# A change to a kernel

A Trainium2 kernel in raw Bass. Each change is traced through the code before it is run; then its result is given, and at the end why.

## The inputs

From the reference program:

~~~python
kernel_name = 'mk_gnn_resnorm_d4_gnn_r8_4d13f4'
~~~

The reference program's inputs, by name, type and shape:

~~~text
x: float32 [6250, 128]
src: int32 [100000]
dst: int32 [100000]
edge_attr_128: float32 [100000, 128]
edge_type_4: int32 [100000]
L0_gnn_W: float32 [4, 128, 128]
L0_gnn_att_vectors: float32 [5, 4, 64]
L0_gnn_confounder_probs: float32 [5]
L0_gnn_edge_importance: float32 [4]
L0_gnn_bias: float32 [128]
L1_gnn_Ws: float32 [3, 128, 128]
L1_gnn_Wd: float32 [3, 128, 128]
L1_gnn_att_s: float32 [3, 4, 32]
L1_gnn_att_d: float32 [3, 4, 32]
L1_gnn_b: float32 [3, 128]
L2_gnn_u: float32 [1, 64]
L2_gnn_w1a: float32 [256, 256]
L2_gnn_b1a: float32 [256]
L2_gnn_w1b: float32 [256, 256]
L2_gnn_b1b: float32 [256]
L2_gnn_w1c: float32 [256, 256]
L2_gnn_b1c: float32 [256]
L2_gnn_w2a: float32 [384, 256]
L2_gnn_b2a: float32 [256]
L2_gnn_w2b: float32 [256, 128]
L2_gnn_b2b: float32 [128]
L3_gnn_weight: float32 [128, 128]
~~~

## The kernel

This version passes the check below. Parts that the changes do not touch are left out, as marked.

~~~python
import concourse.bass as bass
from concourse import mybir
from contextlib import ExitStack
P = 128
N, E, D = 6250, 100000, 128
NT = -(-N // P)
NTP = NT + 1
NPAD = NTP * P
EC = -(-E // (28 * P)) * 28
EPAD = EC * P
H, C, K5, T4 = 4, 32, 5, 4
S = 4
B = 4
U = 2 * B
WIN = 32
IPC = WIN // S
# ... lines 17 to 23 stand in the diff
CL = 60
# ... lines 25 to 27 left out
REC = 20
# ... lines 29 to 33 left out
HID = 256
W2 = 2 * A0
OWN = D + T4 * H * K5
def gnn(nc, xT, src, dst, windows, edge_windows, W0, W0T, attI, attJ, probs, importance, bias0,
        Ws, WsT, Wd, WdT, attS, attD, bias1, w1a, b1a, w1b, b1b, w1c, b1c, w2a, b2a, w2b, b2b,
        w3T, out):
    fp32, bf16, i32, u32, u16 = (mybir.dt.float32, mybir.dt.bfloat16, mybir.dt.int32, mybir.dt.uint32,
                                     mybir.dt.uint16)
    ALU, ACT, AX = mybir.AluOpType, mybir.ActivationFunctionType, mybir.AxisListType
    ds = bass.ds
    V, A, PE, G = nc.vector, nc.scalar, nc.tensor, nc.gpsimd
# ... lines 45 to 51 left out
    tab1_d = [dram(f"table_layer1_{i}", [NPAD, A1], fp32) for i in range(3)]
# ... lines 53 to 56 left out
    with top:
        def sb(name, shape, dt=fp32, ctx=top):
            return ctx.enter_context(nc.sbuf_tensor(name, shape, dt))
        def pb(name, shape, dt=fp32, ctx=top):
            return ctx.enter_context(nc.psum_tensor(name, shape, dt))
        live = []
        def sem(name):
            live.append(nc.alloc_semaphore(name=name))
            return live[-1]
# ... lines 66 to 69 left out
        def bc(ap, axis, n):
            v = ap.unsqueeze(axis)
            shape = list(v.shape)
            shape[axis] = n
            return v.to_broadcast(shape)
        def flat(ap):
            return ap.rearrange("p a c -> p (a c)")
        xr = sb("xr", [P, NTP, D])
        ident = sb("ident", [P, P])
        identb = sb("identb", [P, P], bf16)
        nid = sb("nid", [P, NTP], i32)
# ... lines 81 to 86 stand in the diff
        strict = sb("strict", [P, P])
# ... lines 88 to 92 left out
        bias = sb("bias", [P, 4, D])
        with ExitStack() as ph:
# ... lines 95 to 105 left out
            CB = QG * IPC
            pool1 = sb("pool1", [P, 2 * 2 * CB * REC + 2 * 2 * (CB + IPC) * REC + 2 * QG * 2 * WIN], fp32, ph)
            pool2 = sb("pool2", [P, NTP * OWN], fp32, ph)
            behind, at = carve(pool1, 0, [CL, NT])
            of_cls, at = carve(pool1, at, [CL, NT])
            up_to, at = carve(pool1, at, [CL, NT])
            val, at1 = carve(pool1, at, [NT, 3, NT])
# ... lines 113 to 120 stand in the diff
                for half in range(2):
                    c, at = carve(pool1, at, [CB, REC], i32)
                    cbuf[v].append(c)
            fbuf = []
            for v in range(2):
                fbuf.append([])
                for half in range(2):
                    c, at = carve(pool1, at, [CB + IPC, REC], i32)
                    fbuf[v].append(c)
            we = []
# ... lines 131 to 147 stand in the diff
            oneH = [sb(f"oneH{i}", [P, NT, STEP], bf16, ph) for i in range(2)]
            ones = sb("ones", [P, P], fp32, ph)
            zerob = sb("zerob", [P, P], bf16, ph)
            upto = sb("upto", [P, P], fp32, ph)
            nrev = sb("nrev", [P, NT], fp32, ph)
# ... lines 153 to 158 left out
            strictb = sb("strictb", [P, P], bf16, ph)
# ... lines 160 to 167 stand in the diff
            dmax = sb("dmax", [NT, 1], fp32, ph)
            cnti = sb("cnti", [NT, 2], i32, ph)
# ... lines 170 to 190 left out
            totals = sb("totals", [1, 2], fp32, ph)
            tripi = sb("tripi", [1, 2], i32, ph)
# ... lines 193 to 199 left out
            aJ = sb("aJ", [P, H * K5], fp32, ph)
# ... lines 201 to 207 stand in the diff
                stage.append(c)
                c, at = carve(flat(xr[:, :, :]), at, [OWN])
                stageN.append(c)
            histp = pb("histp", [P, 512], fp32, ph)
            misc = pb("misc", [P, 512], fp32, ph)
            cnt = [pb(f"cnt{w}", [P, 512], fp32, ph) for w in range(2)]
# ... lines 214 to 220 stand in the diff
            wp = sem("score_weights_done")
            w_ok = sem("score_weights_copied")
# ... lines 223 to 230 left out
            hist_done = sem("hist_done")
# ... lines 232 to 250 left out
            rec_out = sem("records_stored")
# ... lines 252 to 258 stand in the diff
            blank = sem("buffers_blank")
            ex = sem("probs_exp_ready")
            own0_out = sem("own_parts_stored")
            xr_ok = sem("own_rows_copied")
            NCONST = 20
            r0 = flat(rhs0[:, :, :])
            block = ph.enter_context(nc.Block())
            def rounds_of(eng):
# ... lines 267 to 275 stand in the diff
                                (bias[:, 1:4, :], bias1.partition_broadcast(P)),
# ... lines 277 to 291 stand in the diff
                        to = sp.value_load(base_q[v][0:1, 0:1], min_val=0, max_val=GMAX - CB)
# ... lines 293 to 298 stand in the diff
                for half, d in enumerate((rec_d, rec0_d)):
                    sp.dma_start(d[:, ds(end, PADI), :], padr[half][:, :, :]).then_inc(rec_out, 16)
                sp.wait_ge(xr_ok, 1)
                sp.dma_start(own0_d, xown[:, :, D:OWN]).then_inc(own0_out, 16)
# ... lines 303 to 308 left out
            def _(pool):
# ... lines 310 to 360 left out
                for j in range(NT):
                    G.indirect_dma_start(out=xown[:, j, :], out_offset=None, in_=node0_d,
                                         in_offset=bass.IndirectOffsetOnAxis(
# ... lines 364 to 390 stand in the diff
                dve.wait_ge(hist_done, 1)
                V.tensor_copy(degIn[:, :], histp[:, 0:NT])
                dve.drain()
                V.tensor_scalar(rsn[:, :], degIn[:, :], float(CL - 1), -1.0, ALU.min, ALU.mult).then_inc(degs, 1)
# ... lines 395 to 437 left out
                last.then_inc(ranks, 1)
                dve.wait_ge(ordered, 1)
                V.tensor_copy(infos[:, :, :], misc[:, 0:2 * NT].rearrange("p (w j) -> p w j", w=2)).then_inc(info_ok, 1)
                V.tensor_copy(nid[:, 0:NT], misc[:, 2 * NT:3 * NT])
# ... lines 442 to 447 stand in the diff
# ... lines 448 to 464 left out
# ... lines 465 to 471 stand in the diff
                V.tensor_scalar(late[:, 0:1], starts[:, 1:2], float(WIN), None, ALU.mult)
# ... lines 473 to 475 left out
                V.drain().then_inc(trips_ok, 1)
# ... lines 477 to 563 left out
                with dve.Fori(0, n) as i:
                    records(i, 0)
                    choose(i + 1, nxt, True)
# ... lines 567 to 573 stand in the diff
# ... lines 574 to 576 left out
# ... lines 577 to 600 stand in the diff
                    at = slice(j * P, (j + 1) * P)
                    for q, (bank, cols, op) in enumerate(((tabp[0], W2, r0[:, 0:W2]), (tabp[1], W2, r0[:, W2:2 * W2]),
                                                          (ownp, OWN, rhsN[:, :]))):
# ... lines 604 to 615 stand in the diff
                for c in counted:
# ... lines 617 to 623 left out
                for l in range(3):
# ... lines 625 to 636 stand in the diff
                PE.matmul(misc[:, NT:2 * NT], ones[:, :], degIn[:, :], start=True, stop=True).then_inc(prefix, 1)
                pe.wait_ge(cls_ok, 1)
                for q in range(CL // CLS):
                    if q:
                        pe.wait_ge(cls_use, q)
# ... lines 642 to 648 stand in the diff
                    last = PE.matmul(misc[:, 0:3 * NT], one_lo[:, j, :], val[:, j, :, :].rearrange("p w j -> p (w j)"),
                                     start=(j == 0), stop=(j == NT - 1))
                last.then_inc(ordered, 1)
# ... lines 652 to 657 left out
                PE.matmul(misc[:, 2:4], ones[0:NT, :], cntf[:, :], start=True, stop=True).then_inc(ends_ps, 1)
                def select(i):
                    pe.wait_ge(sel_ok, i + 1)
                    for w in range(5):
                        last = PE.matmul(misc[:, w * 2 * QG:(w + 1) * 2 * QG], sel_l[:, w, :], oneq[:, :],
# ... lines 663 to 682 stand in the diff
                v = wps[:, 0:160].rearrange("p (t w) -> p t w", t=T4)
                A.activation(rhs0[:, :, D:A0], v[:, :, 0:20], ACT.Copy)
# ... lines 685 to 691 stand in the diff
                                                          (tabp[1], W2, stage[j % STG][:, W2:2 * W2]),
# ... lines 693 to 701 stand in the diff
                        for q in range(QG):
                            r = act.value_load(place_q[v][0:1, q:q + 1], min_val=0, max_val=CB)
                            for half in range(2):
                                last = A.activation(
                                    fbuf[v][half][:, ds(r, IPC), :].rearrange("p u w -> p (u w)").bitcast(u16),
                                    cbuf[v][half][:, q * IPC:(q + 1) * IPC, :].rearrange("p u w -> p (u w)").bitcast(u16),
# ... lines 708 to 713 stand in the diff
            return eng.value_load(trips[0:1, 0:1], min_val=1, max_val=GMAX // U - 3)
        fresh_semaphores()
        h = sb("h", [P, NTP, D])
        def node_table(tag, frm, rhs, pieces, stage, table, source=None):
            with ExitStack() as ph:
# ... lines 719 to 776 left out
                def _(pool):
# ... lines 778 to 782 left out
                    for j in range(NTP):
                        pool.wait_ge(staged, j + 2)
                        G.indirect_dma_start(out=table, out_offset=bass.IndirectOffsetOnAxis(
# ... lines 786 to 792 stand in the diff
            with ExitStack() as ph:
# ... lines 794 to 809 left out
                PROD = (0, 1, 2, 1)
                prod = [*prod, sb(f"prod_{tag}", [P, S, T * D], fp32, ph)]
                carry = [sb(f"carry_{tag}{u}", [P, T * D], fp32, ph) for u in range(2)]
                sums = [[pb(f"sums_{tag}{b}{u}", [P, 512], fp32, ph) for u in range(B)] for b in range(2)]
                rec_in = [sem(f"rec_in_{tag}{b}") for b in range(2)]
                own_in = [sem(f"own_in_{tag}{b}") for b in range(2)]
                rec_read = [sem(f"rec_read_by_vector_{tag}{b}") for b in range(2)]
# ... lines 817 to 823 left out
                summed = sem(f"products_summed_{tag}")
                carried = sem(f"sum_before_shrunk_{tag}")
                z_ok = sem(f"exponential_sums_ready_{tag}")
# ... lines 827 to 832 stand in the diff
                @block.sync
                def _(sp):
                    def fetch(i, b):
# ... lines 836 to 847 left out
                        for u in range(B):
# ... lines 849 to 854 stand in the diff
                            sp.dma_start(sum_d[s][0:NPAD, :].rearrange("(r p) c -> p r c", p=P),
                                         bc(blank, 1, NTP)).then_inc(zeroed, 16)
# ... lines 857 to 865 left out
                def _(pool):
                    def gather(i, b):
                        pool.wait_ge(rec_in[b], (i + 1) * 16 * NREC)
                        for u in range(B):
                            pool.wait_ge(prods, (i * 2 + b) * B + u + 1)
                            pool.sem_inc(gate_p, 1)
                            for s in range(S):
                                at = (idx[b][:, u, s:s + 1] if T > 1 else
                                      rec[b][:, u, R_SRC + s:R_SRC + s + 1]).bitcast(u32)
# ... lines 875 to 880 stand in the diff
# ... lines 881 to 884 left out
                def _(act):
# ... lines 886 to 901 left out
                    with act.Fori(0, n) as i:
                        for b in range(2):
# ... lines 904 to 911 left out
                            for u in range(B):
                                act.wait_ge(carried, k * B + u + 1)
                                act.wait_ge(kept, k * B + u + 2 * B)
                                keep(js[u], run_z[b][:, :, u], sums[b][u - 1] if u else sums[1 - b][B - 1])
                    j = act.value_load(tile[1][0:1, B:B + 1], min_val=0, max_val=NT)
                    act.wait_ge(summed, n * U + 4)
                    act.wait_ge(kept, n * U + 2 * B)
# ... lines 919 to 937 stand in the diff
# ... lines 938 to 1013 left out
                    def weights(k, b):
# ... lines 1015 to 1024 left out
                        V.tensor_tensor_scan(run_z[b][:, :, :].rearrange("p l u -> p (l u)"),
                                             shrink[b][:, 0, :, :].rearrange("p l u -> p (l u)"),
                                             item_z[:, :, :].rearrange("p l u -> p (l u)"), 0.0, ALU.mult, ALU.add
# ... lines 1028 to 1033 stand in the diff
                    n = turns(dve)
# ... lines 1035 to 1040 left out
                    dve.drain()
# ... lines 1042 to 1050 stand in the diff
                            weights(k, b)
# ... lines 1052 to 1059 left out
                            weigh(k, b, 3)
# ... lines 1061 to 1066 stand in the diff
            def vector(dve):
# ... lines 1068 to 1087 left out
        with ExitStack() as att:
            SUMS0 = NTP * T4 * H * (C + 1)
            ROOM0 = NTP * T4 * A0
            big = sb("big", [P, max(ROOM0, SUMS0 + U * S * A0)], fp32, att)
# ... lines 1092 to 1102 left out
            def scratch(T):
                hf = flat(h[:, :, :])
                n = S * T * D
                prod = [hf[:, v * n:(v + 1) * n].rearrange("p (s w) -> p s w", s=S) for v in range(2)]
                zt = hf[:, 2 * n:2 * n + B * S * T4 * H * K5].rearrange(
                    "p (u s w) -> p u s w", u=B, s=S) if T > 1 else None
                return prod, zt
# ... lines 1110 to 1140 left out
                def _(act):
                    ln_s(act)
# ... lines 1143 to 1146 left out
            for b in range(2):
                v, at = room(at, B, S, A1)
# ... lines 1149 to 1164 stand in the diff
                        V.tensor_scalar(s1, a[:, :, :, C], 1e-16, None, ALU.add)
# ... lines 1166 to 1176 left out
                        else:
# ... lines 1178 to 1183 stand in the diff
                            ln_s(act)
# ... lines 1185 to 1200 left out
                def _(sp):
                    for to, frm in ((w1[:, :, :], w1a), (w2[:, :, :], w1b), (w3[:, :, :], w1c), (w4[:, :, :], w2a),
                                    (w5[:, :, :], w2b), (ba[:, :], b1a), (bb[:, :], b1b),
                                    (bcr[:, :], b1c.partition_broadcast(P)), (b4[:, :], b2a.partition_broadcast(P)),
                                    (b5[:, :], b2b.partition_broadcast(P))):
                        sp.dma_start(to, frm).then_inc(wm_in, 16)
                    sp.wait_ge(wm_in, 160)
# ... lines 1208 to 1361 left out
                    def join(i, u):
                        g = i * U + u
                        for f in range(2):
                            dve.wait_ge(lin1, g * 2 + f + 1)
                            V.tensor_tensor(h0[f][:, :], h0[f][:, :], ps1[f][:, :], ALU.add).then_inc(both1, 1)
                        dve.wait_ge(rec_in[u], (i + 1) * 16)
                        dve.wait_ge(lin2, g * 2 + 2)
                        V.tensor_copy(off[u % 2][:, :], rec[u][:, R_ANY:R_ANY + S].bitcast(fp32)).then_inc(masks, 1)
# ... lines 1370 to 1401 left out
                has = sb("has", [P, NTP], fp32, ph)
# ... lines 1403 to 1517 left out
                def _(dve):
                    V.tensor_tensor(xr[:, :, :], xr[:, :, :], bc(b5[:, :], 1, NTP), ALU.add)
                    dve.drain()
                    ln_v(dve)
                @block.scalar
                def _(act):
                    ln_s(act)
        fresh_semaphores()
        with ExitStack() as ph:
# ... lines 1527 to 1537 left out
            blank = sb("blank", [P, D], fp32, ph)
# ... lines 1539 to 1561 left out
                def _(sp):
                    sp.dma_start(w3[:, :], w3T).then_inc(w_in, 16)
                    sp.wait_ge(w_in, 16)
# ... lines 1565 to 1576 left out
                def _(dve):
                    V.memset(blank[:, :], 0.0).then_inc(blank_ok, 1)
                    V.tensor_scalar(iso[:, :], degO[:, :], 1.0, None, ALU.max).then_inc(deg_ok, 1)
                    V.tensor_scalar(spare[:, :], place[:, :], float(NT * P), None, ALU.add)
                    dve.wait_ge(root, 1)
                    V.reciprocal(iso[:, :], iso[:, :])
                    dve.drain()
                    V.tensor_tensor(h[:, :, :], xr[:, :, :], bc(iso[:, :], 2, D), ALU.mult)
                @block.scalar
                def _(act):
                    act.wait_ge(deg_ok, 1)
                    A.activation(iso[:, :], iso[:, :], ACT.Sqrt).then_inc(root, 1)
            with nc.Block() as block:
                @block.sync
                def _(sp):
                    n = turns(sp)
                    with sp.Fori(0, n) as i:
                        for u in range(U):
                            sp.wait_ge(used, i * U + u + 1)
                            sp.dma_start(rec[u][:, :], rec_d[:, ds(i * U + u, 1), :]
                                         .rearrange("p a w -> p (a w)")).then_inc(rec_in[u], 16)
# ... lines 1598 to 1618 left out
                def _(act):
                    act.sem_inc(msg_ok, 2)
                    n = turns(act)
                    with act.Fori(0, n) as i:
                        for u in range(U):
                            g, v = i * U + u, u % 2
                            act.wait_ge(msg_ps, g + 3)
                            act.wait_ge(passed, g * S + 2 * S)
                            A.activation(flat(msg[u][:, :, :]), psM[v][:, :], ACT.Copy).then_inc(msg_ok, 1)
# ... lines 1628 to 1677 left out
            with ExitStack() as fi:
                q = [sb(f"q{s}", [P, NT, D], fp32, fi) for s in range(2)]
                xn = sb("xn", [P, NT, D], fp32, fi)
                ison = sb("ison", [P, NT], fp32, fi)
# ... lines 1682 to 1714 left out
                    def _(act):
                        A.activation(ison[:, :], degOn[:, :], ACT.Sqrt).then_inc(mroot, 1)
# ... lines 1717 to 1758 left out
                    def _(dve):
                        dve.sem_inc(relud, 1)
                        def body(i, vs):
                            for v in vs:
                                dve.wait_ge(mult, i * 2 + v + 2)
                                x_ = flat(xn[:, ds(i * 2 + v, 1), :])
                                V.scalar_tensor_tensor(x_, pm[v][:, 0:D], 0.0, x_, ALU.max, ALU.add).then_inc(relud, 1)
                        per_tile(dve, body)
                ln_v, ln_s = normalised(xn[:, :, :], sq, mean[:, :], var[:, :], "L3")
                with nc.Block() as block:
                    @block.vector
                    def _(dve):
                        ln_v(dve)
                        V.drain().then_inc(out_ok, 1)
                    @block.scalar
                    def _(act):
                        ln_s(act)
                    @block.sync
                    def _(sp):
                        sp.wait_ge(out_ok, 1)
                        full = N // P
                        sp.dma_start(out[0:full * P, :].rearrange("(j p) c -> p j c", p=P),
                                     xn[:, 0:full, :]).then_inc(out_out, 16)
                        sp.dma_start(out[full * P:N, :], xn[0:N - full * P, full, :]).then_inc(out_out, 16)
                        sp.wait_ge(out_out, 32)
def lay_out(inputs):
    import numpy as np
    g = {k: np.asarray(v) for k, v in inputs.items()}
# ... lines 1787 to 1794 stand in the diff
    arrays["edge_windows"] = np.stack([a[k:k + E + 1] for k in range(S)], axis=1).reshape(E + 1, S * D)
    W0 = g["L0_gnn_W"]
# ... lines 1797 to 1799 left out
    for name, part in (("attI", att[:, :, :C]), ("attJ", att[:, :, C:])):
# ... lines 1801 to 1803 left out
        arrays[name] = a.reshape(D, H * K5)
# ... lines 1805 to 1808 left out
        arrays[name] = g["L1_gnn_" + name].transpose(1, 0, 2)
        arrays[name + "T"] = g["L1_gnn_" + name].transpose(2, 0, 1)
    for name, part in (("attS", g["L1_gnn_att_s"]), ("attD", g["L1_gnn_att_d"])):
# ... lines 1812 to 1814 left out
        arrays[name] = a.reshape(D, 3, H)
# ... lines 1816 to 1827 left out
    arrays = {f"in_{k}": np.ascontiguousarray(v) for k, v in arrays.items()}
# ... lines 1829 to 1834 left out
    arrays, _ = lay_out(inputs)
# ... lines 1836 to 1841 left out
~~~

## The check

Each version is built for the chip and then run in the instruction-level simulator with its race detector on. The run must end, and the outputs must be finite and agree with the reference within bounds. A version can fail by a data race, a semaphore race, a deadlock, NaN or inf, wrong values, a read of memory that it has not written, or a refusal by the build. The simulator fills memory that was never written with NaN and refuses most reads of bytes that still belong to an earlier tile.

## Change 1, to the kernel above

~~~diff
--- before.py
+++ after.py
@@ -17,7 +17,10 @@
 QG = 13
 STEP = 14
 STEPS = EC // (2 * STEP)
-EARLY, MIDDLE = 0, 20
+EARLY, MIDDLE = 12, 28
+HSTEP = 16
+HTURNS = 25
+EC2 = HTURNS * 2 * HSTEP
 STG = 4
 PADI = 2 * U + U
 RMAX = 160
@@ -81,6 +84,9 @@
         degI = sb("degI", [P, NTP])
         degO = sb("degO", [P, NTP])
         degOn = sb("degOn", [P, NT])
+        alone = sb("alone", [P, NT])
+        rlo = sb("rlo", [P, NT], bf16)
+        rhi = sb("rhi", [P, NT], bf16)
         trips = sb("trips", [1, 1], i32)
         iotaT = sb("iotaT", [P, T4])
         place = sb("place", [P, 1])
@@ -113,8 +119,6 @@
             one_lo, at = carve(pool1, 0, [NT, P])
             one_hi, at = carve(pool1, at, [NT, NT])
             assert at <= 3 * CL * NT
-            one_lo2, at = carve(pool1, 0, [NT, P])
-            one_hi2, at = carve(pool1, at, [NT, NT])
             cbuf, at = [], 0
             for v in range(2):
                 cbuf.append([])
@@ -131,17 +135,15 @@
             for v in range(2):
                 c, at = carve(pool1, at, [QG, 2 * WIN], i32)
                 we.append(c)
-            e32, part, at = [], [], 0
-            for w in range(2):
-                c, at = carve(pool2, at, [EC], i32)
-                e32.append(c)
+            part = []
+            e32, at = carve(pool2, 0, [EC], i32)
             for q in range(2):
                 c, at = carve(pool2, at, [EC], i32)
                 part.append(c)
             xTs, at = carve(pool2, at, [NT * P])
             xown, _ = carve(pool2, 0, [NTP, OWN])
-            lo = [sb(f"lo_{w}", [P, EC], bf16, ph) for w in "ds"]
-            hi = [sb(f"hi_{w}", [P, EC], bf16, ph) for w in "ds"]
+            lo = sb("lo_d", [P, EC], bf16, ph)
+            hi = sb("hi_d", [P, EC], bf16, ph)
             wide = sb("wide", [P, P, STEP], bf16, ph)
             row128 = sb("row128", [P, P], bf16, ph)
             oneL = [sb(f"oneL{i}", [P, P, STEP], bf16, ph) for i in range(2)]
@@ -160,8 +162,6 @@
             rank = sb("rank", [P, NT], fp32, ph)
             ranki = sb("ranki", [P, NT], i32, ph)
             rparts = sb("rparts", [P, 2, NT], i32, ph)
-            rlo = sb("rlo", [P, NT], bf16, ph)
-            rhi = sb("rhi", [P, NT], bf16, ph)
             tot = sb("tot", [P, NT], fp32, ph)
             incl = sb("incl", [P, NT], fp32, ph)
             infos = sb("infos", [P, 2, NT], fp32, ph)
@@ -201,7 +201,6 @@
             aS = sb("aS", [P, 3, H], fp32, ph)
             aD = sb("aD", [P, 3, H], fp32, ph)
             rhsN = sb("rhsN", [P, OWN], fp32, ph)
-            b0 = sb("b0", [1, D], fp32, ph)
             stage, stageN, at = [], [], 0
             for v in range(STG):
                 c, at = carve(flat(xr[:, :, :]), at, [T4 * A0])
@@ -214,7 +213,7 @@
             tabp = [pb(f"tabp{q}", [P, 512], fp32, ph) for q in range(2)]
             ownp = pb("ownp", [P, 512], fp32, ph)
             wps = pb("wps", [P, 512], fp32, ph)
-            edges_in = [sem("edges_in_d"), sem("edges_in_s")]
+            edges_in = sem("edges_in_d")
             cst2 = sem("consts_first")
             w_in = sem("weights_in")
             x_in = sem("features_in")
@@ -252,7 +251,6 @@
             trips_ok = sem("trip_counts_ready")
             pads_ok = sem("pad_records_ready")
             rows_in = sem("rows_in")
-            degO_ps = sem("out_degrees_ordered")
             gate_p, gate_s, gate_a = sem("pool_gate_records"), sem("sync_gate_records"), sem("act_gate_records")
             gate_v = sem("vector_gate_records")
             mx = sem("probs_max_ready")
@@ -267,9 +265,9 @@
                 return eng.value_load(rounds[0:1, 0:1], min_val=1, max_val=RMAX)
             @block.sync
             def _(sp):
-                sp.dma_start(e32[0][:, :], dst).then_inc(edges_in[0], 16)
+                sp.dma_start(e32[:, :], dst).then_inc(edges_in, 16)
                 for to, frm in ((wT[:, :, :], W0T), (aI[:, :], attI), (aJ[:, :], attJ),
-                                (rhs0[:, :, 0:D], W0), (b0[:, :], bias0.partition_broadcast(1)),
+                                (rhs0[:, :, 0:D], W0), (bias[:, 0, :], bias0.partition_broadcast(P)),
                                 (wsT[:, :, :], WsT), (wdT[:, :, :], WdT),
                                 (aS[:, :, :], attS), (aD[:, :, :], attD), (rhs1[:, :, 0:D], Ws),
                                 (impt[:, :], importance.partition_broadcast(P)),
@@ -277,15 +275,12 @@
                                 (soft[:, :], probs.partition_broadcast(P))):
                     sp.dma_start(to, frm).then_inc(w_in, 16)
                 sp.dma_start(xTs[:, :], xT).then_inc(x_in, 16)
-                sp.dma_start(e32[1][:, :], src).then_inc(edges_in[1], 16)
-                for j in range(NT):
+                sp.sem_inc(rec_out, 64)
+                def store_table(j):
                     sp.wait_ge(tab_sb, 3 * j + 3)
                     sp.dma_start(tab0_d[j * P:(j + 1) * P, :], stage[j % STG][:, :]).then_inc(tab_out[j % STG], 16)
                     sp.dma_start(node0_d[j * P:(j + 1) * P, :], stageN[j % STG][:, :]).then_inc(tab_out[j % STG], 16)
-                sp.wait_ge(trips_ok, 1)
-                sp.sem_inc(rec_out, 64)
-                n = rounds_of(sp)
-                with sp.Fori(0, n) as i:
+                def store_records(i):
                     for v in range(2):
                         sp.wait_ge(packed[v], i + 2)
                         sp.sem_inc(gate_s, 1)
@@ -293,6 +288,15 @@
                         sp.wait_ge(rec_out, (i * 2 + v) * 32 + 64)
                         for half, d in enumerate((rec_d, rec0_d)):
                             sp.dma_start(d[:, ds(to, CB), :], fbuf[v][half][:, 0:CB, :]).then_inc(rec_out, 16)
+                for j in range(MIDDLE):
+                    store_table(j)
+                store_records(0)
+                for j in range(MIDDLE, NT):
+                    store_table(j)
+                sp.wait_ge(trips_ok, 1)
+                n = rounds_of(sp)
+                with sp.Fori(1, n) as i:
+                    store_records(i)
                 end = sp.value_load(tripi[0:1, 0:1], min_val=0, max_val=GMAX - PADI)
                 sp.wait_ge(pads_ok, 2)
                 sp.wait_ge(rec_out, n * 64 + 64)
@@ -364,27 +368,22 @@
                                              ap=nid[:, j:j + 1].bitcast(u32), axis=0)).then_inc(rows_in, 16)
             @block.vector
             def _(dve):
-                def split(w):
-                    dve.wait_ge(edges_in[w], 16)
-                    V.tensor_scalar(part[0][:, :], e32[w][:, :], P - 1, None, ALU.bitwise_and)
-                    V.tensor_scalar(part[1][:, :], e32[w][:, :], 7, None, ALU.arith_shift_right)
-                    dve.drain()
-                    V.tensor_copy(lo[w][:, :], part[0][:, :])
-                    V.tensor_copy(hi[w][:, :], part[1][:, :])
-                    dve.drain()
-                def one_hots(w, first, last):
-                    with dve.Fori(first, last) as i:
-                        for v in range(2):
-                            dve.wait_ge(counted[v], i + w * STEPS + 1)
-                            at = (i * 2 + v) * STEP
-                            V.tensor_tensor(oneL[v][:, :, :], bc(lo[w][:, ds(at, STEP)], 1, P),
-                                            wide[:, :, :], ALU.is_equal)
-                            V.tensor_tensor(oneH[v][:, :, :], bc(hi[w][:, ds(at, STEP)], 1, NT),
-                                            wide[:, 0:NT, :], ALU.is_equal).then_inc(onehot[v], 1)
-                split(0)
+                dve.wait_ge(edges_in, 16)
+                V.tensor_scalar(part[0][:, :], e32[:, :], P - 1, None, ALU.bitwise_and)
+                V.tensor_scalar(part[1][:, :], e32[:, :], 7, None, ALU.arith_shift_right)
+                dve.drain()
+                V.tensor_copy(lo[:, :], part[0][:, :])
+                V.tensor_copy(hi[:, :], part[1][:, :])
+                dve.drain()
                 dve.wait_ge(cst2, NCONST)
-                one_hots(0, 0, STEPS)
-                split(1)
+                with dve.Fori(0, STEPS) as i:
+                    for v in range(2):
+                        dve.wait_ge(counted[v], i + 1)
+                        at = (i * 2 + v) * STEP
+                        V.tensor_tensor(oneL[v][:, :, :], bc(lo[:, ds(at, STEP)], 1, P),
+                                        wide[:, :, :], ALU.is_equal)
+                        V.tensor_tensor(oneH[v][:, :, :], bc(hi[:, ds(at, STEP)], 1, NT),
+                                        wide[:, 0:NT, :], ALU.is_equal).then_inc(onehot[v], 1)
                 V.tensor_copy(identb[:, :], ident[:, :])
                 V.tensor_copy(strictb[:, :], strict[:, :])
                 V.tensor_copy(onesb[:, :], ones[:, :])
@@ -442,6 +441,7 @@
                 V.tensor_copy(degI[:, 0:NT], misc[:, NT:2 * NT])
                 V.memset(degI[:, NT:NTP], 0.0)
                 V.memset(degO[:, NT:NTP], 0.0)
+                V.tensor_scalar(alone[:, :], nrev[:, :], float(8191 - N) + 0.5, None, ALU.is_lt)
                 V.tensor_scalar(nid[:, NT:NTP], place[:, :], float(NT * P), None, ALU.add)
                 dve.wait_ge(turned, 1)
                 V.tensor_reduce(dmax[:, :], cnt[1][0:NT, P:2 * P], AX.X, ALU.max)
@@ -465,7 +465,7 @@
                 V.tensor_tensor(starts[:, :], ends[:, :], cntf[:, :], ALU.subtract)
                 V.tensor_scalar(rgrid[:, :], rgrid[:, :], totals[:, 1:2], None, ALU.is_lt)
                 V.tensor_copy(tripi[:, 0:1], totals[:, 0:1])
-                V.tensor_scalar(tripi[:, 1:2], totals[:, 0:1], float(U - 1), None, ALU.add)
+                V.tensor_scalar(tripi[:, 1:2], totals[:, 0:1], float(U - 1), float(U * (HTURNS + 1)), ALU.add, ALU.max)
                 dve.drain()
                 V.tensor_reduce(roundf[:, :], rgrid[:, :], AX.X, ALU.add)
                 V.tensor_scalar(trips[:, :], tripi[:, 1:2], U.bit_length() - 1, None, ALU.arith_shift_right)
@@ -567,7 +567,6 @@
                     records(i, 1)
                     V.tensor_copy(chunk[:, :, :], nxt[:, :, :])
                     dve.drain()
-                one_hots(1, 0, STEPS)
                 V.tensor_reduce(tot[:, 0:1], soft[:, :], AX.X, ALU.max)
                 dve.drain()
                 V.tensor_scalar(soft[:, :], soft[:, :], tot[:, 0:1], None, ALU.subtract).then_inc(mx, 1)
@@ -577,24 +576,12 @@
                 V.reciprocal(tot[:, 2:3], tot[:, 1:2])
                 dve.drain()
                 V.tensor_scalar(soft[:, :], soft[:, :], tot[:, 2:3], None, ALU.mult)
-                dve.wait_ge(hist_done, 2)
-                dve.wait_ge(rec_out, n * 64 + 64)
                 V.memset(xown[:, NT:NTP, :], 0.0)
-                V.tensor_copy(degOn[:, :], histp[:, 0:NT])
-                dve.drain()
-                V.tensor_tensor(one_hi2[:, :, :], bc(rhi[:, :], 2, NT), bc(row128[:, 0:NT], 1, NT), ALU.is_equal)
-                V.tensor_tensor(one_lo2[:, :, :], bc(rlo[:, :], 2, P), bc(row128[:, :], 1, NT), ALU.is_equal)
-                dve.drain()
-                V.tensor_tensor(one_hi2[:, :, :], one_hi2[:, :, :], bc(degOn[:, :], 2, NT), ALU.mult).then_inc(ranks, 1)
-                V.tensor_scalar(incl[:, :], nrev[:, :], float(8191 - N) + 0.5, None, ALU.is_lt)
-                dve.drain()
-                V.tensor_tensor(degOn[:, :], degOn[:, :], incl[:, :], ALU.max)
+                dve.drain()
                 dve.wait_ge(rows_in, 16 * NT)
                 for v in range(STG):
                     dve.wait_ge(tab_out[v], 32 * uses(v))
-                V.tensor_copy(xr[:, :, :], xown[:, :, 0:D]).then_inc(xr_ok, 1)
-                dve.wait_ge(ordered, 2)
-                V.tensor_copy(degO[:, 0:NT], cnt[0][:, 0:NT])
+                V.tensor_tensor(xr[:, :, :], xown[:, :, 0:D], bc(bias[:, 0, :], 1, NTP), ALU.add).then_inc(xr_ok, 1)
             @block.tensor
             def _(pe):
                 def table_tile(j):
@@ -604,12 +591,9 @@
                         if j:
                             pe.wait_ge(tab_sb, (j - 1) * 3 + q + 1)
                         last = PE.matmul(bank[:, 0:cols], xTs[:, at], op, start=True, stop=True)
-                        if q == 2:
-                            last = PE.matmul(bank[:, 0:D], ones[0:1, :], b0[:, :], start=False, stop=True,
-                                             skip_group_check=True)
                         last.then_inc(tab_ps, 1)
-                def count(w, i, v):
-                    pe.wait_ge(onehot[v], i + 1 + w * STEPS)
+                def count(i, v):
+                    pe.wait_ge(onehot[v], i + 1)
                     for t in range(STEP):
                         last = PE.matmul(histp[:, 0:NT], oneL[v][:, :, t], oneH[v][:, :, t], start=False, stop=False)
                     last.then_inc(counted[v], 1)
@@ -625,12 +609,9 @@
                     PE.matmul(wps[:, 160 + 8 * l:164 + 8 * l], wsT[:, l, :], aS[:, l, :], start=True, stop=True)
                     last = PE.matmul(wps[:, 164 + 8 * l:168 + 8 * l], wdT[:, l, :], aD[:, l, :], start=True, stop=True)
                 last.then_inc(wp, 1)
-                pe.wait_ge(w_ok, 1)
-                pe.wait_ge(rhsn_ok, 1)
-                pe.wait_ge(x_in, 16)
-                for i in range(STEPS):
+                with pe.Fori(0, STEPS) as i:
                     for v in range(2):
-                        count(0, i, v)
+                        count(i, v)
                 PE.matmul(histp[:, 0:NT], zerob[:, :], zerob[:, 0:NT], start=False, stop=True).then_inc(hist_done, 1)
                 pe.wait_ge(degs, 1)
                 PE.matmul(misc[:, 0:NT], strict[:, :], degIn[:, :], start=True, stop=True)
@@ -642,7 +623,10 @@
                     c = flat(in_cls[:, q * CLS:(q + 1) * CLS, :])
                     PE.matmul(cnt[0][:, 0:CLS * NT], strictb[:, :], c, start=True, stop=True)
                     PE.matmul(cnt[1][:, 0:CLS * NT], onesb[:, :], c, start=True, stop=True).then_inc(cls_cnt, 1)
-                for j in range(EARLY, MIDDLE):
+                pe.wait_ge(w_ok, 1)
+                pe.wait_ge(rhsn_ok, 1)
+                pe.wait_ge(x_in, 16)
+                for j in range(EARLY):
                     table_tile(j)
                 pe.wait_ge(ranks, 1)
                 for j in range(NT):
@@ -663,20 +647,14 @@
                                          start=True, stop=True)
                     last.then_inc(sel_ps, 1)
                 select(0)
+                for j in range(EARLY, MIDDLE):
+                    table_tile(j)
+                select(1)
                 for j in range(MIDDLE, NT):
                     table_tile(j)
                 n = rounds_of(pe)
-                with pe.Fori(0, n) as i:
+                with pe.Fori(1, n) as i:
                     select(i + 1)
-                PE.matmul(histp[:, 0:NT], zerob[:, :], zerob[:, 0:NT], start=True, stop=False)
-                with pe.Fori(0, STEPS) as i:
-                    for v in range(2):
-                        count(1, i, v)
-                PE.matmul(histp[:, 0:NT], zerob[:, :], zerob[:, 0:NT], start=False, stop=True).then_inc(hist_done, 1)
-                pe.wait_ge(ranks, 2)
-                for j in range(NT):
-                    last = PE.matmul(cnt[0][:, 0:NT], one_lo2[:, j, :], one_hi2[:, j, :], start=(j == 0), stop=(j == NT - 1))
-                last.then_inc(ordered, 1)
             @block.scalar
             def _(act):
                 act.wait_ge(wp, 1)
@@ -685,7 +663,7 @@
                 A.activation(rhsN[:, D:OWN].rearrange("p (t w) -> p t w", t=T4), v[:, :, 20:40], ACT.Copy)
                 A.activation(rhs1[:, :, D:D + 2 * H], wps[:, 160:184].rearrange("p (l w) -> p l w", l=3), ACT.Copy
                              ).then_inc(w_ok, 1)
-                for j in range(NT):
+                def stage_tile(j):
                     if j >= STG:
                         act.wait_ge(tab_out[j % STG], j // STG * 32)
                     for q, (bank, cols, to) in enumerate(((tabp[0], W2, stage[j % STG][:, 0:W2]),
@@ -693,9 +671,7 @@
                                                           (ownp, OWN, stageN[j % STG][:, :]))):
                         act.wait_ge(tab_ps, j * 3 + q + 1)
                         A.activation(to, bank[:, 0:cols], ACT.Copy).then_inc(tab_sb, 1)
-                act.wait_ge(trips_ok, 1)
-                n = rounds_of(act)
-                with act.Fori(0, n) as i:
+                def pack(i):
                     for v in range(2):
                         act.wait_ge(rec_ok[v], i + 1)
                         act.sem_inc(gate_a, 1)
@@ -708,6 +684,15 @@
                                     ACT.Copy)
                             last = A.drain()
                         last.then_inc(packed[v], 1)
+                for j in range(MIDDLE):
+                    stage_tile(j)
+                pack(0)
+                for j in range(MIDDLE, NT):
+                    stage_tile(j)
+                act.wait_ge(trips_ok, 1)
+                n = rounds_of(act)
+                with act.Fori(1, n) as i:
+                    pack(i)
                 act.wait_ge(mx, 1)
                 A.activation(soft[:, :], soft[:, :], ACT.Exp).then_inc(ex, 1)
         def turns(eng):
@@ -786,7 +771,7 @@
                             ap=nid[:, j:j + 1].bitcast(u32), axis=0), in_=stage[:, j, :], in_offset=None
                         ).then_inc(rows_out, 16)
                     pool.wait_ge(rows_out, 16 * NTP)
-        def attention(tag, T, table, own, acc, g, prod, zt, blank=None):
+        def attention(tag, T, table, own, acc, g, prod, zt, blank=None, count=None):
             L = T * H
             ZW = H * K5 if T > 1 else H
             OW = T * ZW
@@ -827,6 +812,13 @@
                 tiles_read = sem(f"tiles_read_{tag}")
                 kept = sem(f"sums_kept_{tag}")
                 blank_ok, zeroed = sem(f"zeros_ready_{tag}"), sem(f"sums_zeroed_{tag}")
+                if count is not None:
+                    ids, halves, lo, hi, wide, oneL, oneH, none = count
+                    ids_in, wide_ok = sem("sources_in"), sem("wide_ready")
+                    onehot = [sem(f"source_one_hot{b}") for b in range(2)]
+                    counted = [sem(f"source_counted{b}") for b in range(2)]
+                    hist_ok = sem("sources_counted")
+                    HIST = slice(256, 256 + NT)
                 NREC = 3 if T > 1 else 1
                 ahead = T > 1
                 block = ph.enter_context(nc.Block())
@@ -849,6 +841,8 @@
                             j = sp.value_load(rec[b][0:1, u, R_J:R_J + 1], min_val=0, max_val=NT)
                             sp.dma_start(ob[b][:, u, :], own[:, ds(j, 1), :].rearrange("p a w -> p (a w)")
                                          ).then_inc(own_in[b], 16)
+                    if count is not None:
+                        sp.dma_start(ids, src).then_inc(ids_in, 16)
                     if blank is not None:
                         sp.wait_ge(blank_ok, 1)
                         for s in range(S):
@@ -875,6 +869,9 @@
                                 G.indirect_dma_start(out=g[b][:, u, s, :], out_offset=None, in_=table,
                                                      in_offset=bass.IndirectOffsetOnAxis(ap=at, axis=0)
                                                      ).then_inc(gathered[b], 16)
+                    if count is not None:
+                        G.iota(wide, [[1, P], [0, HSTEP]], base=0, channel_multiplier=0,
+                               allow_small_or_imprecise_dtypes=True).then_inc(wide_ok, 1)
                     n = turns(pool)
                     with pool.Fori(0, n) as i:
                         for b in range(2):
@@ -919,19 +916,43 @@
                     keep(j, run_z[1][:, :, B], sums[1][B - 1])
                 @block.tensor
                 def _(pe):
-                    pe.sem_inc(summed, 4)
-                    n = turns(pe)
-                    with pe.Fori(0, n) as i:
+                    def turn(i, counting):
                         for b in range(2):
                             for u in range(B):
                                 pe.wait_ge(prods, (i * 2 + b) * B + u + 1 + 2 * B)
                                 pe.wait_ge(kept, (i * 2 + b) * B + u + 2)
+                                if counting and u == 0:
+                                    pe.wait_ge(onehot[b], i + 1)
+                                    for t in range(HSTEP):
+                                        last = PE.matmul(sums[b][0][:, HIST], oneL[b][:, :, t], oneH[b][:, :, t],
+                                                         start=False, stop=False, skip_group_check=True)
+                                    last.then_inc(counted[b], 1)
                                 for s in range(S):
                                     PE.matmul(sums[b][u][:, 0:T * D], ident[:, :], prod[PROD[u]][:, s, :],
-                                              start=(s == 0), stop=False)
+                                              start=(s == 0), stop=False, skip_group_check=True)
                                 pe.wait_ge(carried, (i * 2 + b) * B + u + 1)
                                 PE.matmul(sums[b][u][:, 0:T * D], ident[:, :], carry[u % 2][:, :],
-                                          start=False, stop=True).then_inc(summed, 1)
+                                          start=False, stop=True, skip_group_check=True).then_inc(summed, 1)
+                    pe.sem_inc(summed, 4)
+                    n = turns(pe)
+                    if count is None:
+                        with pe.Fori(0, n) as i:
+                            turn(i, False)
+                    else:
+                        pe.wait_ge(wide_ok, 2)
+                        for b in range(2):
+                            PE.matmul(sums[b][0][:, HIST], identb[:, :], none[:, 0:NT],
+                                      start=True, stop=False, skip_group_check=True)
+                            pe.sem_inc(counted[b], 1)
+                        with pe.Fori(0, HTURNS) as i:
+                            turn(i, True)
+                        with pe.Fori(HTURNS, n) as i:
+                            turn(i, False)
+                        pe.wait_ge(kept, n * U + 2 * B + 1)
+                        for b in range(2):
+                            last = PE.matmul(sums[b][0][:, HIST], identb[:, :], none[:, 0:NT],
+                                             start=False, stop=True, skip_group_check=True)
+                        last.then_inc(hist_ok, 1)
                 @block.vector
                 def _(dve):
                     def scores(i, b):
@@ -1028,6 +1049,16 @@
                                              ).then_inc(z_ok, 1)
                     if blank is not None:
                         V.memset(blank, 0.0).then_inc(blank_ok, 1)
+                    if count is not None:
+                        V.memset(none, 0.0).then_inc(wide_ok, 1)
+                        dve.wait_ge(ids_in, 16)
+                        V.tensor_scalar(halves[0], ids, P - 1, None, ALU.bitwise_and)
+                        V.tensor_scalar(halves[1], ids, 7, None, ALU.arith_shift_right)
+                        dve.drain()
+                        V.tensor_copy(lo, halves[0])
+                        V.tensor_copy(hi, halves[1])
+                        dve.drain()
+                        dve.wait_ge(wide_ok, 2)
                     for c in rec_read:
                         dve.sem_inc(c, 1)
                     dve.sem_inc(prods, 2 * B)
@@ -1042,9 +1073,15 @@
                     if ahead:
                         scores(0, 0)
                         maxima(0, 0)
-                    with dve.Fori(0, n) as i:
+                    def turn(i, counting):
                         for b in range(2):
                             k = i * 2 + b
+                            if counting:
+                                dve.wait_ge(counted[b], i + 1)
+                                at = (i * 2 + b) * HSTEP
+                                V.tensor_tensor(oneL[b], bc(lo[:, ds(at, HSTEP)], 1, P), wide, ALU.is_equal)
+                                V.tensor_tensor(oneH[b], bc(hi[:, ds(at, HSTEP)], 1, NT), wide[:, 0:NT, :],
+                                                ALU.is_equal).then_inc(onehot[b], 1)
                             if not ahead:
                                 scores(i, b)
                                 maxima(k, b)
@@ -1061,6 +1098,18 @@
                             if ahead:
                                 maxima(k + 1, 1 - b)
                             carry_on(k, b, 3)
+                    if count is None:
+                        with dve.Fori(0, n) as i:
+                            turn(i, False)
+                    else:
+                        with dve.Fori(0, HTURNS) as i:
+                            turn(i, True)
+                        with dve.Fori(HTURNS, n) as i:
+                            turn(i, False)
+                        dve.wait_ge(hist_ok, 1)
+                        V.tensor_copy(degOn[:, :], sums[0][0][:, HIST])
+                        dve.drain()
+                        V.tensor_tensor(degOn[:, :], degOn[:, :], sums[1][0][:, HIST], ALU.add)
         def normalised(v, t, mean, var, tag):
             half = sem(f"variance_{tag}")
             root = sem(f"root_{tag}")
@@ -1149,16 +1198,69 @@
                 g1.append(v)
             s1, at = room(at, NT, H)
             zeros, at = room(at, D)
+            def room_of(at, dt, *shape):
+                size = 1
+                for k in shape:
+                    size *= k
+                words = size if dt in (fp32, i32) else size // 2
+                names = "abcd"[:len(shape)]
+                return big[:, at:at + words].bitcast(dt).rearrange(
+                    f"p ({' '.join(names)}) -> p {' '.join(names)}", **dict(zip(names, shape))), at + words
+            spare1 = at
+            ids, at = room_of(at, i32, EC2)
+            halves = []
+            for w in range(2):
+                v, at = room_of(at, i32, EC2)
+                halves.append(v)
+            lo, at = room_of(at, bf16, EC2)
+            hi, at = room_of(at, bf16, EC2)
+            wide, at = room_of(at, bf16, P, HSTEP)
+            oneL, oneH = [], []
+            for b in range(2):
+                v, at = room_of(at, bf16, P, HSTEP)
+                oneL.append(v)
+                v, at = room_of(at, bf16, NT, HSTEP)
+                oneH.append(v)
+            none, at = room_of(at, bf16, P)
+            one_lo, at = room_of(spare1, fp32, NT, P)
+            one_hi, at = room_of(at, fp32, NT, NT)
+            row128, at = room_of(at, fp32, P)
+            count = (ids, halves, lo, hi, wide, oneL, oneH, none)
+            def order_degrees(ph):
+                degp = pb("degp", [P, 512], fp32, ph)
+                row_ok, one_ok, deg_ps = sem("row_ready"), sem("rank_one_hots_ready_d"), sem("out_degrees_ordered")
+                def pool_part(pool):
+                    G.iota(row128, [[1, P]], base=0, channel_multiplier=0,
+                           allow_small_or_imprecise_dtypes=True).then_inc(row_ok, 1)
+                def vector_part(dve):
+                    dve.wait_ge(row_ok, 1)
+                    V.tensor_tensor(one_hi, bc(rhi[:, :], 2, NT), bc(row128[:, 0:NT], 1, NT), ALU.is_equal)
+                    V.tensor_tensor(one_lo, bc(rlo[:, :], 2, P), bc(row128, 1, NT), ALU.is_equal)
+                    dve.drain()
+                    V.tensor_tensor(one_hi, one_hi, bc(degOn[:, :], 2, NT), ALU.mult)
+                    V.drain().then_inc(one_ok, 1)
+                    V.tensor_tensor(degOn[:, :], degOn[:, :], alone[:, :], ALU.max)
+                    dve.wait_ge(deg_ps, 1)
+                    V.tensor_copy(degO[:, 0:NT], degp[:, 0:NT])
+                def tensor_part(pe):
+                    pe.wait_ge(one_ok, 1)
+                    for j in range(NT):
+                        last = PE.matmul(degp[:, 0:NT], one_lo[:, j, :], one_hi[:, j, :], start=(j == 0), stop=(j == NT - 1))
+                    last.then_inc(deg_ps, 1)
+                return pool_part, vector_part, tensor_part
             for l in range(3):
                 node_table(f"L1{l}", h, rhs1,
                            [(0, 0, D + 2 * H, rhs1[:, l, :],
                              [(0, A1, lambda t: flat(stage1[:, ds(t, 1), :])),
                               (A1, A1 + H, lambda t: flat(own1[:, ds(t, 1), :]))])],
                            stage1, tab1_d[l])
-                attention(f"L1{l}", 1, tab1_d[l], own1, acc1, g1, *scratch(1), blank=zeros if l == 0 else None)
+                attention(f"L1{l}", 1, tab1_d[l], own1, acc1, g1, *scratch(1), blank=zeros if l == 0 else None,
+                          count=count if l == 0 else None)
                 if l == 2:
                     ln_v, ln_s = normalised(xr[:, :, :], h[:, :, :], mean[:, :], var[:, :], "L1")
-                with nc.Block() as block:
+                with ExitStack() as ph:
+                    block = ph.enter_context(nc.Block())
+                    parts = order_degrees(ph) if l == 0 else None
                     @block.vector
                     def _(dve):
                         a = acc1[:, 0:NT, :].rearrange("p j (l c) -> p j l c", c=C + 1)
@@ -1178,6 +1280,16 @@
                             V.tensor_tensor(xr[:, :, :], xr[:, :, :], h[:, :, :], ALU.add)
                             dve.drain()
                             ln_v(dve)
+                        if l == 0:
+                            dve.drain()
+                            parts[1](dve)
+                    if l == 0:
+                        @block.gpsimd
+                        def _(pool):
+                            parts[0](pool)
+                        @block.tensor
+                        def _(pe):
+                            parts[2](pe)
                     if l == 2:
                         @block.scalar
                         def _(act):
@@ -1787,8 +1899,8 @@
     def padded(a, rows, value=0):
         return np.concatenate([a, np.full((rows - a.shape[0],) + a.shape[1:], value, a.dtype)])
     arrays = {"xT": padded(g["x"], NT * P).T}
-    for name in ("src", "dst"):
-        arrays[name] = padded(g[name], EPAD, NT * P).reshape(P, EC)
+    for name, columns in (("src", EC2), ("dst", EC)):
+        arrays[name] = padded(g[name], columns * P, NT * P).reshape(P, columns)
     s, t = padded(g["src"], E + WIN + 1), padded(g["edge_type_4"], E + WIN + 1)
     arrays["windows"] = np.stack([a[k:k + E + 1] for a in (s, t) for k in range(WIN)], axis=1)
     a = padded(g["edge_attr_128"], E + S + 1)
~~~

### Trace

**Step 1. Inventory, in diff order.**
- Constants: EARLY 12, MIDDLE 28, HSTEP 16, HTURNS 25, EC2 = 25·2·16 = 800.
- `rlo`, `rhi` move to the top scope, and `alone` is added there. `one_lo2`, `one_hi2`, `e32[1]`, `lo_s`, `hi_s` and `b0` go.
- `pool2`: one `e32`, two `part`, then `xTs`.
- `edges_in` becomes one semaphore, and `degO_ps` goes.
- Sync: `bias[:, 0, :]` is loaded; `store_records(0)` falls between tables 27 and 28; a Fori from 1 follows.
- Vector: the source histogram leaves phase 0; `alone` is computed; `tripi[1]` gets a floor of 208; bias 0 is added into `xr`.
- Tensor: the destination count becomes a Fori, `w_ok`/`rhsn_ok`/`x_in` waits move later, `select(1)` is peeled, and the second count goes.
- Scalar: `pack(0)` is peeled.
- `attention` gets `count`: columns 256:305 of `sums[0][0]` and `sums[1][0]`, semaphores `onehot`, `counted`, `wide_ok`, `hist_ok`.
- Layer-1 scratch is carved from `big`; `order_degrees` reorders the degrees.
- `src` is padded to 800 columns.

**Step 2. Phase 0 aliasing.** EC = 784, so `xTs` occupies words 2352 to 8624 of `pool2`. The zeroed `xown` row 49 occupies words 10192 to 10400. Does the memset, no longer behind the `rec_out` wait, strike `xTs`? No, the ranges are disjoint. That removed wait protected `pool1`, where `one_lo2` overwrote the record buffers; those writes are removed too.

**Step 3. Bias 0.** `bias[:, 0, :]` is written under that name by a DMA in the `w_in` group. Vector reads it after `rows_in` reaches 16·49, which follows tables built from `rhs0` of the same group, and after it has read `soft`, also of that group. The individual `w_in` waits are left out. Row 49 now holds the bias instead of zero; real output rows end at node 6249, in row 48.

**Step 4. Can the peeled round deadlock?** Tensor runs `select(0)`, tables 12 to 27, `select(1)`, then table 28. Scalar stages tables 0 to 27, then waits `rec_ok[v] >= 1`. Vector runs `records(0,0)`, `choose(1)`, `records(0,1)`. `choose(1)` needs `select(1)`, which sits before table 28, so it does not need scalar to leave `pack(0)`. Sync stores tables 0 to 27 before `store_records(0)`; staging buffers are therefore released. Later, `select(i + 1)` for i from 1 to n−1 yields selects 2 to n, for n+1 in total, as before. No cycle appears in the printed waits.

**Step 5. Sync credit.** `sp.sem_inc(rec_out, 64)` moves ahead of the table stores. For i=0, v=0 the wait is 64; for v=1 it is 96, needing both DMAs of v=0. The full increment is demanded each time.

**Step 6. Trip count and input size.** `trips` becomes at least 208 >> 3 = 26, so `Fori(HTURNS, n)` runs at least once. The source columns cover 800·128 = 102400 ids, above 100000. Padding id 6272 gives hi = 49, which matches none of 0 to 48, so padding is not counted.

**Step 7. Count handshakes.** Tensor gives `counted[b]` 1 at the start; vector's trip 0 waits 1 and increments `onehot[b]`; tensor waits 1, then increments `counted` to 2. Trip 12 waits 13 on both sides, and trip 24 waits 25. Last column start is (24·2+1)·16 = 784, ending at 800. `wide_ok` reaches 2 from gpsimd's iota and vector's memset. All buffers are written before use.

**Step 8. Scratch.** `one_lo` overlays `ids` and the one-hots in a later block, after the counting block. Its writer waits `row_ok`, and the matmuls wait `one_ok`, raised on a drain. The offset before `spare1` is left out, so no exact total for `big` can be formed. Operands are in SBUF, with bf16 pairs or fp32 pairs to the matmuls; gpsimd only writes SBUF.

**Step 9. Does the histogram survive in the shared bank?** `sums[b][0]` is [P,512] fp32, exactly one 2 KiB bank. The setup matmul writes zeros to columns 256:305 with `start=True`, setting their bits.

Turn 0, b=0, u=0: sixteen matmuls with `start=False` accumulate the first 16 columns of ids. Next comes `PE.matmul(sums[b][u][:, 0:T * D], ..., start=(s == 0), stop=False, skip_group_check=True)`. With s=0 this carries the first-in-group flag. As the Trainium skill's PSUM page states, such a matmul clears the written bits over the whole bank in the quadrants it writes, whichever columns it names. Here it writes all 128 partitions, so bits for 256:305 are cleared while the data stays.

**Step 10. Later turns.** Turn 1, b=0: the first of sixteen count matmuls finds clear bits and overwrites the turn-0 partial count. The other fifteen accumulate onto that one. The sums then clear the bits again. Turn 12 keeps only its own sixteen columns, and so does turn 24. Does `skip_group_check` close this? Nothing in the code makes the flag a written bit; the matmul still starts a group.

**Step 11. The end.** From turn 25 to n−1, no count matmul runs, but each turn starts a sums group in the bank, so 256:305 stays with clear bits. The final `PE.matmul(sums[b][0][:, HIST], identb, none, start=False, stop=True)` multiplies zeros. On clear bits it overwrites, leaving 0 in both banks. Vector then forms `degOn` = 0 + 0 for every node.

**Step 12. Effect on results.** `order_degrees` multiplies the one-hots by zero, so `degO` is 0. Later `V.tensor_scalar(iso[:, :], degO[:, :], 1.0, None, ALU.max)` turns every out-degree into 1, so its square root and reciprocal stay 1. About 16 edges leave a typical node, so the scale is off by about 4 for the GCN stage. `degOn` becomes 0 or `alone`, feeding a square root, which stays finite. The rest of that use is left out.

**Step 13. Ordering around the bank.** The count matmuls follow the same `kept` wait as the sums, so scalar's earlier read of that bank is done. The final read waits `kept >= n * U + 2 * B + 1` on tensor, then `hist_ok` on vector. No collision shows.

**Step 14. Weighing.** Peeling, aliasing and handshakes hold in the printed lines. The fault is certain on every schedule: each sums group start erases the written bits of the count sharing its bank, and the last zero matmul overwrites the remains. It raises no error by itself. The forecast is finite but wrong output through lost source degrees.

Verdict before the run: it gives wrong values (chance of passing: 24 in 100).

### Result

The version produced NaN or inf.

~~~text
NonfiniteError: ison has 800000 nonfinite elements, 99.64923469387756%
~~~

## Trying a fix

Steps 9 to 11 found this fault. The 800000 bad elements are 6250 nodes times 128 columns; the 22 padding nodes keep 1 from `alone`, and a likely reciprocal turns zero degrees infinite. Each turn's count must leave the bank for SBUF before the next one overwrites it.

~~~diff
--- before.py
+++ after.py
@@ -818,5 +818,4 @@
                     onehot = [sem(f"source_one_hot{b}") for b in range(2)]
                     counted = [sem(f"source_counted{b}") for b in range(2)]
-                    hist_ok = sem("sources_counted")
                     HIST = slice(256, 256 + NT)
                 NREC = 3 if T > 1 else 1
@@ -926,5 +925,5 @@
                                     for t in range(HSTEP):
                                         last = PE.matmul(sums[b][0][:, HIST], oneL[b][:, :, t], oneH[b][:, :, t],
-                                                         start=False, stop=False, skip_group_check=True)
+                                                         start=(t == 0), stop=(t == HSTEP - 1), skip_group_check=True)
                                     last.then_inc(counted[b], 1)
                                 for s in range(S):
@@ -943,15 +942,9 @@
                         for b in range(2):
                             PE.matmul(sums[b][0][:, HIST], identb[:, :], none[:, 0:NT],
-                                      start=True, stop=False, skip_group_check=True)
-                            pe.sem_inc(counted[b], 1)
+                                      start=True, stop=True, skip_group_check=True).then_inc(counted[b], 1)
                         with pe.Fori(0, HTURNS) as i:
                             turn(i, True)
                         with pe.Fori(HTURNS, n) as i:
                             turn(i, False)
-                        pe.wait_ge(kept, n * U + 2 * B + 1)
-                        for b in range(2):
-                            last = PE.matmul(sums[b][0][:, HIST], identb[:, :], none[:, 0:NT],
-                                             start=False, stop=True, skip_group_check=True)
-                        last.then_inc(hist_ok, 1)
                 @block.vector
                 def _(dve):
@@ -1052,4 +1045,5 @@
                     if count is not None:
                         V.memset(none, 0.0).then_inc(wide_ok, 1)
+                        V.memset(degOn[:, :], 0.0)
                         dve.wait_ge(ids_in, 16)
                         V.tensor_scalar(halves[0], ids, P - 1, None, ALU.bitwise_and)
@@ -1079,4 +1073,7 @@
                             if counting:
                                 dve.wait_ge(counted[b], i + 1)
+                                dve.wait_ge(kept, (i * 2 + b) * B + 2)
+                                V.tensor_tensor(degOn[:, :], degOn[:, :], sums[b][0][:, HIST], ALU.add)
+                                dve.drain()
                                 at = (i * 2 + b) * HSTEP
                                 V.tensor_tensor(oneL[b], bc(lo[:, ds(at, HSTEP)], 1, P), wide, ALU.is_equal)
@@ -1107,8 +1104,9 @@
                         with dve.Fori(HTURNS, n) as i:
                             turn(i, False)
-                        dve.wait_ge(hist_ok, 1)
-                        V.tensor_copy(degOn[:, :], sums[0][0][:, HIST])
-                        dve.drain()
-                        V.tensor_tensor(degOn[:, :], degOn[:, :], sums[1][0][:, HIST], ALU.add)
+                        dve.wait_ge(kept, n * U + 2 * B + 1)
+                        for b in range(2):
+                            dve.wait_ge(counted[b], HTURNS + 1)
+                            V.tensor_tensor(degOn[:, :], degOn[:, :], sums[b][0][:, HIST], ALU.add)
+                            dve.drain()
         def normalised(v, t, mean, var, tag):
             half = sem(f"variance_{tag}")
~~~

Each group of sixteen now starts afresh, and vector adds it to `degOn` before releasing the next one-hots. Turn 0 adds the setup zeros, and the last groups are added at the end, so each id counts once. A start leaves the data of other columns intact. The new `kept` wait, the one tensor already uses, guards the bank; left-out increments could make it deadlock or race, which seems unlikely. Chance of passing: 77 in 100.

The patched version passed the check.

The run confirms that the count now survives: `degOn` collects each group in SBUF, so the patch cures the fault; it was not run on a chip. It puts an add and a drain into each of the 50 counting half-turns, and still reads both banks once at the end. That the added `kept` waits are needed is untested. "must leave the bank" is stronger than the rule: a bank of its own, as `histp` was, would also keep the count. Here, however, the eight `sums` tiles of one bank each already fill the eight banks of PSUM, so one would first have to be freed. The reciprocal was a guess at left-out lines.

## Why change 1 failed

The deciding rule is on the Trainium skill's PSUM page: a first-in-group matmul clears the written bits of the whole 2 KiB bank in the quadrants it writes, and a matmul without that flag overwrites where a bit is clear. Before the change the count had `histp`, a bank in which no other group started while it ran. By the same rule a chip would lose the count too (not run).

The trace in hindsight. Steps 9 to 11 found the real cause. Step 12 stops too early: it says "`degOn` becomes 0 or `alone`, feeding a square root, which stays finite" and adds only that the rest of that use is left out. The square root of zero is indeed finite, but the forecast was then made as if the path ended there.

The printed `iso` path shows the pattern: `ACT.Sqrt`, then `V.reciprocal(iso[:, :], iso[:, :])`, made safe by a `max` with 1.0. For `degOn` the only printed floor is `alone`, computed from `nrev` with `float(8191 - N) + 0.5`, and it appears to cover only the padding nodes. A zero count for a real node therefore reaches `A.activation(ison[:, :], degOn[:, :], ACT.Sqrt)` unguarded, and a scale named like `iso` should have raised the question of division. Step 14's forecast of "finite but wrong output" rests on this and is the false one; the run reported nonfinite elements in `ison`. The `degO` half of step 12 stands, since `iso` is floored at 1. The patched version leaves that floor as it was and passes once the counts are kept.

To carry over. When an accumulator is put into spare columns of a PSUM bank that other groups restart, check what each `start=True` does to the written bits of the whole bank. When a count is lost to zero, follow it past the square root to any reciprocal before choosing between wrong values and inf.
